# A change to a kernel

A Trainium2 kernel in raw Bass. Each change is traced through the code before it is run; then its result is given, and at the end why.

## The inputs

From the reference program:

~~~python
kernel_name = 'mk_seq_postln_d1_jaxref_r8_4a6538'
_drawn_inputs = setup_inputs
def setup_inputs(seed: int=0):
    np.random.seed(seed)
    _w = jnp.asarray
    def _L0_attn_setup():
        import jax, jax.numpy as jnp
        import numpy as np
        D_MODEL = 128
        NUM_HEADS = 16
        HEAD_DIM = D_MODEL // NUM_HEADS
        MAX_SEQ_LEN = 256
        def _rope_tables(seq_len, head_dim):
            inv_freq = 1.0 / 10000.0 ** (jnp.arange(0, head_dim, 2, dtype=jnp.float32) / head_dim)
            pos = jnp.arange(seq_len, dtype=jnp.float32)
            freqs = jnp.einsum('i,j->ij', pos, inv_freq)
            return (jnp.cos(freqs), jnp.sin(freqs))
        def _apply_rope(x, cos_half, sin_half):
            x_even = x[..., ::2]
            x_odd = x[..., 1::2]
            rot_even = x_even * cos_half - x_odd * sin_half
            rot_odd = x_even * sin_half + x_odd * cos_half
            return jnp.stack([rot_even, rot_odd], axis=-1).reshape(x.shape)
        key = jax.random.key(seed)
        ks = jax.random.split(key, 9)
        B, S = (2, 256)
        glorot = lambda k: jax.random.normal(k, (D_MODEL, D_MODEL), dtype=jnp.float32) * (1.0 / np.sqrt(D_MODEL))
        return {'x': jax.random.normal(ks[0], (B, S, D_MODEL), dtype=jnp.float32), 'wq': glorot(ks[1]), 'bq': jnp.zeros((D_MODEL,), jnp.float32), 'wk': glorot(ks[2]), 'bk': jnp.zeros((D_MODEL,), jnp.float32), 'wv': glorot(ks[3]), 'bv': jnp.zeros((D_MODEL,), jnp.float32), 'wo': glorot(ks[4]), 'bo': jnp.zeros((D_MODEL,), jnp.float32)}
    _L0_attn_in = _L0_attn_setup()
    def _L0_ffn_setup():
        import jax, jax.numpy as jnp
        import numpy as np
        H = 128
        E = 8
        B, S = (4, 256)
        key = jax.random.key(seed)
        k1, k2, k3, k4 = jax.random.split(key, 4)
        x = jax.random.normal(k1, (B, S, H), dtype=jnp.float32)
        wg = jax.random.normal(k2, (H, E), dtype=jnp.float32) * 0.02
        W = jax.random.normal(k3, (E, H, H), dtype=jnp.float32) * 0.02
        b = jax.random.normal(k4, (E, H), dtype=jnp.float32) * 0.02
        return {'x': x, 'wg': wg, 'W': W, 'b': b}
    _L0_ffn_in = _L0_ffn_setup()
    _d = {'L0_attn_x': _L0_attn_in['x'], 'L0_attn_wq': _L0_attn_in['wq'], 'L0_attn_bq': _L0_attn_in['bq'], 'L0_attn_wk': _L0_attn_in['wk'], 'L0_attn_bk': _L0_attn_in['bk'], 'L0_attn_wv': _L0_attn_in['wv'], 'L0_attn_bv': _L0_attn_in['bv'], 'L0_attn_wo': _L0_attn_in['wo'], 'L0_attn_bo': _L0_attn_in['bo'], 'L0_ffn_wg': _L0_ffn_in['wg'], 'L0_ffn_W': _L0_ffn_in['W'], 'L0_ffn_b': _L0_ffn_in['b']}
    _x0 = _d['L0_attn_x']
    _d['L0_attn_x'] = jax.random.normal(jax.random.fold_in(jax.random.key(seed), 1), (16, 256, 128), dtype=_x0.dtype)
    del _x0
    return _d
def setup_inputs(seed=0):
    import zlib
    import numpy as np
    out = dict(_drawn_inputs(seed))
    spreads = {'L0_attn_bq': (0.0, 0.456),
     'L0_attn_bk': (0.0, 0.573),
     'L0_attn_bv': (0.0, 0.1),
     'L0_attn_bo': (0.0, 0.1)}
    factors = {'L0_ffn_b': 8.0}
    for name, (base, spread) in spreads.items():
        noise = np.random.default_rng([zlib.crc32(name.encode()), seed]).standard_normal(out[name].shape)
        drawn = base * np.exp(spread * noise) if base else spread * noise
        out[name] = jnp.asarray(drawn.astype(out[name].dtype))
    for name, factor in factors.items():
        out[name] = (out[name] * factor).astype(out[name].dtype)
    return out
~~~

## The kernel

This version passes the check below. Parts that the changes do not touch are left out, as marked.

~~~python
import numpy as np
import concourse.bass as bass
from concourse import mybir
from contextlib import ExitStack
B, S, D = 16, 256, 128
H, HD = 16, 8
E = 8
TOK_TILES = S // 128
CAPACITY = B * S // E
GROUPS, GH = 4, 4
BLK = 32
NBLK = S // BLK
SCORE_ROWS = GH * 3 * HD
EPS = 1e-5
NEG = -3.0e9
BIG = float(2.0 ** 100)
SCALE = float(1.0 / np.sqrt(np.float32(HD)))
V_PITCH, V_ROW = 160, 640
V_WINDOW = [0, 96, 320, 416]
CHUNKS = [[(j, (2 * h, 2 * h + 1))] for j in range(4) for h in range(2)]
CHUNKS += [[(4, (0, 1, 2, 3))], [(5, (0, 1, 2, 3)), (7, (0, 1, 2, 3))], [(6, (0, 1, 2, 3))]]
NCH = len(CHUNKS)
B_SLOT, PV_SLOT, SLOTS = 2, 3, NCH + 3
EARLY = 2
CONSTS = {}
def _layout():
    at = 0
    for name, w in (("ident", 128), ("before", 128), ("cos", S), ("sin", S), ("mask_a", BLK), ("mask_b", BLK),
                    ("stacked", BLK), ("head_cols", 128), ("head_is", GH), ("tie", E), ("max_sel", H)):
        CONSTS[name] = (at, w)
        at += w
    return at
NCONST = _layout()
def width(j):
    return S - BLK * j
def parts_of(chunk):
    col, out = 0, []
    for j, groups in chunk:
        for g in groups:
            out.append((j, g, col))
            col += width(j)
    return out
def columns_of(chunk):
    return sum(width(j) * len(gs) for j, gs in chunk)
def layer_kernel(nc, x, wq, bq, wk, bk, wv, bv, wo, bo, wg, W, b, const, expert_rows, out):
    f32, fr, bf = mybir.dt.float32, mybir.dt.float32r, mybir.dt.bfloat16
    ALU, ACT, AX = mybir.AluOpType, mybir.ActivationFunctionType, mybir.AxisListType
    x_t = x.rearrange("b (n p) d -> b p n d", p=128)
    out_t = out.rearrange("b (n p) d -> b p n d", p=128)
    shape = [B, 2, GROUPS, GH, 3, HD, S]
    plain = nc.dram_tensor("plain_parts", shape, f32, kind="Internal").ap()
    turned = nc.dram_tensor("turned_parts", shape, f32, kind="Internal").ap()
    with ExitStack() as ctx:
        def sb(name, shape, dt=f32):
            return ctx.enter_context(nc.sbuf_tensor(name, shape, dt))
        def pb(name, shape):
            return ctx.enter_context(nc.psum_tensor(name, shape, f32))
        def sem(name):
            return ctx.enter_context(nc.semaphore(name))
        cst = sb("cst", [128, NCONST])
        def C(name, rows=slice(0, 128)):
            at, w = CONSTS[name]
            return cst[rows, at:at + w]
# ... lines 64 to 70 left out
        PR = 3
# ... lines 72 to 77 left out
        rot_c, rot_s = rot_cs[:, 0], rot_cs[:, 1]
# ... lines 79 to 84 left out
        one, minus_half = sb("one", [1, 128]), sb("minus_half", [128, 2])
# ... lines 86 to 88 left out
        rot = sb("rot", [128, 2, S])
        rot_hi, rot_lo = sb("rot_hi", [128, 2, S], fr), sb("rot_lo", [128, 2, S], fr)
        turn_hi, turn_lo = sb("turn_hi", [128, 2, S], fr), sb("turn_lo", [128, 2, S], fr)
# ... lines 92 to 105 left out
        z1, x1, z2 = sb("z1", [128, 2, 128]), sb("x1", [128, 2, 128]), sb("z2", [128, 2, 128])
        y_sel, y_out = sb("y_sel", [128, 2, 128]), sb("y_out", [128, 2, 128])
        st1, mv1, rs1 = sb("st1", [128, 2, 6]), sb("mv1", [128, 2, 2]), sb("rs1", [128, 2])
        st2, mv2, rs2 = sb("st2", [128, 2, 6]), sb("mv2", [128, 2, 2]), sb("rs2", [128, 2])
# ... lines 110 to 115 left out
        seen = sb("seen", [128, E], bf)
        kept, n_kept, gate_kept = sb("kept", [128, 2, E]), sb("n_kept", [128, 2]), sb("gate_kept", [128, 2])
        route = sb("route", [128, S], fr)
        ps_a = [pb(f"ps_a{i}", [128, 512]) for i in range(2)]
        ps_b = [pb(f"ps_b{i}", [128, 512]) for i in range(2)]
        ps_pv = pb("ps_pv", [128, 2, S])
        ps_m = pb("ps_m", [128, 2, 512])
        ps_n = pb("ps_n", [128, 512])
        ps_log = ps_n[:, 0:4 * E].rearrange("p (t w e) -> p t w e", t=2, w=2)
        ps_loc = ps_n[:, 32:32 + 2 * E].rearrange("p (t e) -> p t e", t=2)
        ps_route = ps_n[0:E, 64:64 + S]
        names = """w_loaded c_loaded x_loaded res_loaded parts_written aops_loaded0 aops_loaded1 bops_loaded0 bops_loaded1 maxrows_loaded stored
            xt_ready qk_ready v_ready a_ready b_ready pv_ready y_ready x1t_ready logits_ready loc_ready
            ex_ready moe_ready w_ps_ready
            xh_done exp_done x1h_done egate_done maxrows_done
            a_taken xl_done roped v_done max_done widened parted den_done normed pv_copied z1_done st1_done mv1_done rs1_done
            x1_done x1l_done logits_done top_done below_done gate_sum gate_done rank_done first_done chosen_done kept_done nkept_done
            gk_done route_done moe_taken z2_done st2_done mv2_done rs2_done out_done
            ve1_done ve2_done turnhi_done turnlo_done vrows_done rot_done rothi_done rotlo_done xb_done chosenbf_done seen_done
            ready_dve ready_pool ready_act swapped split_hi w_dve""".split()
        s_ = {n: sem(n) for n in names}
        def after(eng, name, t, per=1, k=0):
            n = t * per + k
            if isinstance(n, int):
                n = min(n, B * per)
                if n <= 0:
                    return
            eng.wait_ge(s_[name], n)
        def of_seq(v, t):
            return v[t] if isinstance(t, int) else v[bass.ds(t, 1)].squeeze(0)
        def diag_block(t, g, j):
            return t[:, g, :, :].rearrange("p h x -> p (h x)")[:, j:GH * S:NBLK]
        def has(t):
            return not isinstance(t, int) or 0 <= t < B
        def maxima_at(slot, a, b):
            if slot < NCH - EARLY:
                return (b, slot + EARLY) if has(b) else (None, 0)
            if slot >= SLOTS - EARLY:
                return (a, slot - (SLOTS - EARLY)) if has(a) else (None, 0)
            return None, 0
        block = ctx.enter_context(nc.Block())
        def all_steps(eng, step):
            for s in range(-1, 3):
                step(s, s % 2, lambda o: (s + o) // 2)
            with eng.Fori(0, (B - 4) // 2) as u:
                for k in range(2):
                    step(u * 2 + (3 + k), (3 + k) % 2, lambda o: u + (3 + k + o) // 2)
            for s in range(B - 1, B + 2):
                step(s, s % 2, lambda o: (s + o) // 2)
        N_WEIGHT_DMAS = 12
        PARTS_WRITTEN = 12 * 16
        @block.sync
        def _(sp):
            sp.dma_start(cst[:, :], const).then_inc(s_["c_loaded"], 16)
            w = s_["w_loaded"]
            for i, a in ((0, wq), (2, wk), (4, wv)):
                sp.dma_start(w_in[:, i, :], a).then_inc(w, 16)
            for i, a in ((0, bq), (2, bk), (4, bv), (5, bo)):
                sp.dma_start(bias_rows[:, i, :], a.rearrange("(o n) -> o n", o=1)).then_inc(w, 16)
            sp.dma_start(wo_in[:, :], wo).then_inc(w, 16)
            sp.dma_start(wg_in[:, :], wg).then_inc(w, 16)
            sp.dma_start(w_exp[:, :, :], W.rearrange("e f h -> f e h")).then_inc(w, 16)
            sp.dma_start(b_row[:, :], b.rearrange("(o e) f -> o (e f)", o=1)).then_inc(w, 16)
            sp.wait_ge(s_["ready_pool"], 1)
            sp.dma_start(rows_in[0:E, :], expert_rows).then_inc(w, 16)
            def step(s, p, half):
                a, b, c, d, e = s + 1, s, s - 1, s - 2, s - 3
                q = 1 - p
                if has(a):
                    after(sp, "xt_ready", a)
                    sp.dma_start(x_in[:, :, :], of_seq(x_t, a)).then_inc(s_["x_loaded"], 16)
                if has(d):
                    after(sp, "xb_done", d)
                    sp.dma_start(x_res[:, :, :], of_seq(x_t, d)).then_inc(s_["res_loaded"], 16)
                if has(b):
                    after(sp, "pv_ready", b - 2, NCH, NCH)
                    kp, qp = of_seq(turned, b)[1], of_seq(plain, b)[0]
                    sp.dma_start(q_plain[p][0:SCORE_ROWS, :, :].bitcast(f32), qp.rearrange("g h t d x -> (h t d) g x"))\
                        .then_inc(s_[f"bops_loaded{p}"], 16)
                    for hl in range(GH):
                        sp.dma_start(k_diag[p][24 * hl:24 * hl + 24, :, hl, :].bitcast(f32),
                                     kp[:, hl].rearrange("g t d x -> (t d) g x")).then_inc(s_[f"bops_loaded{p}"], 16)
                if has(e):
                    after(sp, "out_done", e, 1, 1)
                    sp.dma_start(of_seq(out_t, e), y_out[:, :, :]).then_inc(s_["stored"], 16)
                if has(a):
                    for name, src, dst, taus in (("rothi_done", rot_hi, plain, ((0, 1), (1, 2))),
                                                  ("rotlo_done", rot_lo, plain, ((2,), (0,))),
                                                  ("turnhi_done", turn_hi, turned, ((0, 1), (1, 2))),
                                                  ("turnlo_done", turn_lo, turned, ((2,), (0,)))):
                        after(sp, name, a, 1, 1)
                        for qk in range(2):
                            for tau in taus[qk]:
                                sp.dma_start(of_seq(dst, a)[qk, :, :, tau].rearrange("g h d x -> (g h) d x"),
                                             src[:, qk, :].bitcast(f32)).then_inc(s_["parts_written"], 16)
                    after(sp, "parts_written", a, PARTS_WRITTEN, PARTS_WRITTEN)
                    qp, kp = of_seq(turned, a)[0], of_seq(plain, a)[1]
                    after(sp, "a_ready", a - 2, NCH, NCH)
                    sp.dma_start(k_plain[q][0:SCORE_ROWS, :, :].bitcast(f32), kp.rearrange("g h t d x -> (h t d) g x"))\
                        .then_inc(s_[f"aops_loaded{q}"], 16)
                    for hl in range(GH):
                        sp.dma_start(q_diag[q][24 * hl:24 * hl + 24, :, hl, :].bitcast(f32),
                                     qp[:, hl].rearrange("g t d x -> (t d) g x")).then_inc(s_[f"aops_loaded{q}"], 16)
            all_steps(sp, step)
            after(sp, "out_done", B - 1, 1, 1)
            sp.dma_start(of_seq(out_t, B - 1), y_out[:, :, :]).then_inc(s_["stored"], 16)
            sp.wait_ge(s_["stored"], 16 * B)
        @block.gpsimd
        def _(pool):
            def inverse_deviation(mv, rs, n, d):
                after(pool, f"mv{n}_done", d, 2, 2)
                pool.nop(nofuse=True)
                pool.tensor_scalar(rs[:, :], mv[:, :, 1], EPS, None, ALU.add).then_inc(s_[f"ve{n}_done"], 1)
                after(pool, f"ve{n}_done", d, 1, 1)
                pool.tensor_tensor(rs[:, :], rs[:, :], minus_half[:, :], ALU.pow).then_inc(s_[f"rs{n}_done"], 1)
            pool.memset(minus_half[:, :], -0.5)
            pool.memset(rows_in[:, :], 0.0).then_inc(s_["ready_pool"], 1)
            for p in range(2):
                pool.memset(q_diag[p][:, :, :, :].bitcast(f32), 0.0)
                pool.memset(k_diag[p][:, :, :, :].bitcast(f32), 0.0)
                pool.memset(k_plain[p][:, :, :].bitcast(f32), 0.0)
                pool.memset(q_plain[p][:, :, :].bitcast(f32), 0.0).then_inc(s_["ready_pool"], 1)
            pool.memset(seen[:, :], 0.0).then_inc(s_["ready_pool"], 1)
            def step(s, p, half):
                a, b, c, d, e = s + 1, s, s - 1, s - 2, s - 3
                if has(e):
                    inverse_deviation(mv2, rs2, 2, e)
                if has(d):
                    after(pool, "res_loaded", d, 16, 16)
                    after(pool, "z1_done", d)
                    pool.tensor_tensor(x_bias[:, :, :], x_res[:, :, :],
                                       out_bias[:, :].unsqueeze(1).broadcast_to([128, 2, 128]), ALU.add)\
                        .then_inc(s_["xb_done"], 1)
                    inverse_deviation(mv1, rs1, 1, d)
                if has(a):
                    after(pool, "roped", a, 1, 1)
                    pool.tensor_tensor(rot[:, :, :], rot_c[:, :, :], rot_s[:, :, :], ALU.add).then_inc(s_["rot_done"], 1)
                    after(pool, "rot_done", a, 1, 1)
                    after(pool, "parts_written", a, PARTS_WRITTEN)
                    pool.nop(nofuse=True)
                    pool.tensor_copy(rot_hi[:, :, :], rot[:, :, :]).then_inc(s_["rothi_done"], 1)
                    after(pool, "rothi_done", a, 1, 1)
                    pool.tensor_tensor(rot_lo[:, :, :], rot[:, :, :], rot_hi[:, :, :].bitcast(f32), ALU.subtract)\
                        .then_inc(s_["rotlo_done"], 1)
                if has(b):
                    after(pool, "vrows_done", b, 1, 1)
                    after(pool, "pv_ready", b - 2, NCH, NCH)
                    if has(a):
                        after(pool, "rotlo_done", a, 1, 1)
                    elif has(d):
                        after(pool, "rs1_done", d, 1, 1)
                    pool.nop(nofuse=True)
                    for jj in range(4):
                        for hl in range(GH):
                            dst = v_diag[p][BLK * hl:BLK * hl + BLK, jj:NBLK:4, :].rearrange("p t (g c) -> p t g c", c=V_PITCH)
                            src = v_rows[BLK * jj:BLK * jj + BLK, :, :].rearrange("p t (g c) -> p t g c", g=GROUPS)
                            last = pool.tensor_copy(dst[:, :, :, HD * hl:HD * hl + HD], src[:, :, :, HD * hl:HD * hl + HD])
                    last.then_inc(s_["v_done"], 1)
                    after(pool, "v_done", b, 1, 1)
                if has(d):
                    after(pool, "loc_ready", d, 1, 1)
                    for t in range(TOK_TILES):
                        pool.tensor_tensor(seen[:, :], seen[:, :], chosen[:, t, :], ALU.add).then_inc(s_["seen_done"], 1)
                        after(pool, "seen_done", d, 2, t + 1)
            pool.wait_ge(s_["w_dve"], 6)
            all_steps(pool, step)
            inverse_deviation(mv2, rs2, 2, B - 1)
        @block.scalar
        def _(act):
            act.wait_ge(s_["c_loaded"], 16)
            act.wait_ge(s_["ready_pool"], 3)
            for p in range(2):
                for g in range(GROUPS):
                    last = act.activation(
                        k_diag[p][SCORE_ROWS:128, g, :, :],
                        C("max_sel", slice(SCORE_ROWS, 128))[:, GH * g:GH * g + GH].unsqueeze(2).broadcast_to([32, GH, S]),
                        ACT.Copy)
                last.then_inc(s_["ready_act"], 1)
            def step(s, p, half):
                a, b, c, d = s + 1, s, s - 1, s - 2
                q = 1 - p
                for slot in range(SLOTS):
                    k = slot - B_SLOT
                    if has(c) and 0 <= k < NCH:
                        n = columns_of(CHUNKS[k])
                        after(act, "b_ready", c, NCH, k + 1)
                        after(act, "pv_ready", c, NCH, k + 1 - PR)
                        act.activation(probs[:, k % PR, 0:n], ps_b[k % 2][:, 0:n], ACT.Exp, scale=SCALE)\
                            .then_inc(s_["exp_done"], 1)
                    if slot == 1 and has(a):
                        after(act, "xt_ready", a, 1, 1)
                        after(act, "v_ready", a - 2, 1, 1)
                        act.activation(xt_hi[q][:, :], ps_m[:, 1, 0:S], ACT.Copy).then_inc(s_["xh_done"], 1)
                    if slot == 6 and has(d):
                        after(act, "x1t_ready", d, 1, 1)
                        act.activation(x1t_hi[:, :], ps_n[:, 0:S], ACT.Copy).then_inc(s_["x1h_done"], 1)
                    if slot == 8 and has(b):
                        after(act, "v_ready", b, 1, 1)
                        after(act, "v_done", b)
                        act.activation(v_rows[:, :, :], ps_m[:, 0, 0:256].rearrange("p (t c) -> p t c", t=2), ACT.Copy)\
                            .then_inc(s_["vrows_done"], 1)
                    if slot in (7, 9) and has(a):
                        src, dst, n, m = (rot_hi, turn_hi, "rothi_done", "turnhi_done") if slot == 7 else \
                            (rot_lo, turn_lo, "rotlo_done", "turnlo_done")
                        after(act, n, a, 1, 1)
                        after(act, "parts_written", a, PARTS_WRITTEN)
                        act.activation(dst[:, :, :].rearrange("p i (r j) -> p i j r", j=NBLK),
                                       src[:, :, :].bitcast(f32).rearrange("p i (j r) -> p i j r", j=NBLK), ACT.Copy)\
                            .then_inc(s_[m], 1)
                    if slot == 12 and has(b):
                        after(act, "ex_ready", b, 1, 1)
                        after(act, "maxrows_loaded", b, 16)
                        for i in range(4):
                            last = act.activation(max_rows[:, :].rearrange("m (i2 i r) -> m i i2 r", i2=2, i=4)[:, i],
                                                  ps_n[32 * i:32 * i + 32, 0:2 * BLK].rearrange("m (i2 r) -> m i2 r", i2=2),
                                                  ACT.Copy)
                        last.then_inc(s_["maxrows_done"], 1)
                        after(act, "maxrows_done", b, 1, 1)
                        after(act, "pv_ready", b - 2, NCH, NCH)
                        act.dma_start(q_plain[p][SCORE_ROWS:128, :, :].bitcast(f32),
                                      max_rows[:, :].bitcast(f32).unsqueeze(1).broadcast_to([32, GROUPS, S]))\
                            .then_inc(s_["maxrows_loaded"], 16)
                    if slot == 13 and has(c):
                        after(act, "pv_ready", c, NCH, NCH)
                        after(act, "normed", c, 2)
                        act.activation(pv_sums[:, :, :], ps_pv[:, :, :], ACT.Copy).then_inc(s_["pv_copied"], 1)
                    if slot == 9 and has(d):
                        after(act, "below_done", d, 1, 1)
                        act.activation(e_gate[:, :, :], below[:, :, :], ACT.Exp).then_inc(s_["egate_done"], 1)
            all_steps(act, step)
        @block.vector
        def _(dve):
# ... lines 348 to 352 left out
            dve.wait_ge(s_["ready_dve"], 2)
            dve.wait_ge(s_["c_loaded"], 16)
            for p in range(2):
                for g in range(GROUPS):
# ... lines 357 to 362 left out
            dve.tensor_copy(before_bf[:, :], C("before")).then_inc(s_["w_dve"], 1)
            dve.wait_ge(s_["w_loaded"], 16 * N_WEIGHT_DMAS)
            for i in (0, 2):
                for t, rows in ((w_in, 128), (bias_rows, 1)):
                    src, dst = (t[0:rows, i + o, :].rearrange("p (m two) -> p m two", two=2) for o in (0, 1))
                    dve.tensor_scalar(dst[:, :, 0], src[:, :, 1], -1.0, None, ALU.mult)
                    last = dve.tensor_copy(dst[:, :, 1], src[:, :, 0])
            last.then_inc(s_["swapped"], 1)
            dve.wait_ge(s_["swapped"], 1)
            dve.tensor_copy(w_hi[:, :, :], w_in[:, :, :])
# ... lines 373 to 391 left out
            dve.tensor_copy(out_bias[:, :], ps_n[:, 0:128]).then_inc(s_["w_dve"], 1)
            def norm_stats(z, st, mv, n, d):
                for t in range(2):
                    dve.bn_stats(st[:, t, :], z[:, t, :]).then_inc(s_[f"st{n}_done"], 1)
                for t in range(2):
                    after(dve, f"st{n}_done", d, 2, t + 1)
                    dve.nop(nofuse=True)
                    dve.bn_aggr(mv[:, t, :], st[:, t, :]).then_inc(s_[f"mv{n}_done"], 1)
            def invert(c, t):
                tok = slice(128 * t, 128 * t + 128)
                after(dve, "pv_copied", c, 1, 1)
                dve.reciprocal(inv_den[:, :, tok], pv_sums[:, :, tok]).then_inc(s_["den_done"], 1)
            def normalise(c, t):
                tok = slice(128 * t, 128 * t + 128)
                if t == 0:
                    after(dve, "y_ready", c)
                after(dve, "den_done", c, 2, t + 1)
                for g in range(GROUPS):
                    gp, at = g // 2, 64 * (g % 2)
                    last = dve.tensor_tensor(attn[32 * g:32 * g + 32, tok], pv_sums[at:at + 32, gp, tok],
                                             inv_den[at + 32:at + 64, gp, tok], ALU.mult)
                last.then_inc(s_["normed"], 1)
            def output(e):
                after(dve, "rs2_done", e, 1, 1)
                after(dve, "stored", e, 16)
                for t in range(2):
                    last = dve.tensor_scalar(y_out[:, t, :], z2[:, t, :], mv2[:, t, 0:1], rs2[:, t:t + 1],
                                             ALU.subtract, ALU.mult)
                last.then_inc(s_["out_done"], 1)
            def step(s, p, half):
                a, b, c, d, e = s + 1, s, s - 1, s - 2, s - 3
                q = 1 - p
                for slot in range(SLOTS):
                    t, k = maxima_at(slot, a, b)
                    if t is not None:
# ... lines 427 to 430 left out
                        for j, gs in CHUNKS[k]:
                            n = len(gs) * width(j)
                            last = dve.tensor_reduce(row_max[:, NBLK - 1 - j, gs[0]:gs[-1] + 1],
                                                     ps_a[k % 2][:, col:col + n].rearrange("p (g x) -> p g x", g=len(gs)),
                                                     AX.X, ALU.max)
                            col += n
                        last.then_inc(s_["a_taken"], 1)
                    if slot == 0 and has(e):
                        after(dve, "z2_done", e, 2, 2)
                        norm_stats(z2, st2, mv2, 2, e)
                    if slot in (0, 2) and has(d):
                        invert(d, slot // 2)
                    if slot in (1, 3) and has(d):
                        normalise(d, slot // 2)
                    if slot == 2 and has(e):
                        output(e)
                    if slot == 1 and has(a):
                        after(dve, "xh_done", a, 1, 1)
                        dve.tensor_tensor(xt_lo[q][:, :], ps_m[:, 1, 0:S], xt_hi[q][:, :].bitcast(f32), ALU.subtract)\
                            .then_inc(s_["xl_done"], 1)
                    if slot == 4 and has(d):
                        after(dve, "y_ready", d, 1, 1)
                        after(dve, "xb_done", d, 1, 1)
                        dve.tensor_tensor(z1[:, :, :], ps_n[:, 0:2 * 128].rearrange("p (t f) -> p t f", t=2),
                                          x_bias[:, :, :], ALU.add).then_inc(s_["z1_done"], 1)
                        after(dve, "z1_done", d, 1, 1)
                        norm_stats(z1, st1, mv1, 1, d)
                    if slot == 5 and has(d):
                        after(dve, "rs1_done", d, 1, 1)
                        for t in range(2):
                            dve.tensor_scalar(x1[:, t, :], z1[:, t, :], mv1[:, t, 0:1], rs1[:, t:t + 1],
                                              ALU.subtract, ALU.mult).then_inc(s_["x1_done"], 1)
                    if slot == 4 and has(a):
                        after(dve, "qk_ready", a, 1, 1)
                        after(dve, "rot_done", a)
                        for i in range(2):
                            dve.scalar_tensor_tensor(out=rot_c[:, i, :], in0=ps_m[:, 0, S * i:S * i + S],
                                                     scalar=bias_cols[:, 2 * i:2 * i + 1], in1=C("cos"),
                                                     op0=ALU.add, op1=ALU.mult)
                            last = dve.scalar_tensor_tensor(out=rot_s[:, i, :], in0=ps_m[:, 1, S * i:S * i + S],
                                                            scalar=bias_cols[:, 2 * i + 1:2 * i + 2], in1=C("sin"),
                                                            op0=ALU.add, op1=ALU.mult)
                        last.then_inc(s_["roped"], 1)
                    if slot == 7 and has(d):
                        after(dve, "x1h_done", d, 1, 1)
                        dve.tensor_tensor(x1t_lo[:, :], ps_n[:, 0:S], x1t_hi[:, :].bitcast(f32), ALU.subtract)\
                            .then_inc(s_["x1l_done"], 1)
                    if slot == 8 and has(d):
                        after(dve, "logits_ready", d, 1, 1)
                        dve.tensor_reduce(logits[:, :, :], ps_log.rearrange("p t w e -> p t e w"), AX.X, ALU.add)\
                            .then_inc(s_["logits_done"], 1)
                        after(dve, "logits_done", d, 1, 1)
# ... lines 483 to 487 left out
                        dve.scalar_tensor_tensor(out=rank[:, :, :], in0=below[:, :, :], scalar=0.0,
                                                 in1=C("tie").unsqueeze(1).broadcast_to([128, 2, E]),
                                                 op0=ALU.is_ge, op1=ALU.mult).then_inc(s_["rank_done"], 1)
                        after(dve, "rank_done", d, 1, 1)
                        dve.tensor_reduce(first[:, :], rank[:, :, :], AX.X, ALU.max).then_inc(s_["first_done"], 1)
# ... lines 493 to 498 left out
                    if slot == 10 and has(d):
                        after(dve, "egate_done", d, 1, 1)
                        dve.tensor_reduce(e_sum[:, :], e_gate[:, :, :], AX.X, ALU.add).then_inc(s_["gate_sum"], 1)
                        after(dve, "gate_sum", d, 1, 1)
                        dve.reciprocal(gate[:, :], e_sum[:, :]).then_inc(s_["gate_done"], 1)
# ... lines 504 to 508 left out
                        after(dve, "route_done", d, 1, 1)
                        dve.tensor_reduce(n_kept[:, :], kept[:, :, :], AX.X, ALU.add).then_inc(s_["nkept_done"], 1)
                        after(dve, "nkept_done", d, 1, 1)
                        dve.tensor_tensor(gate_kept[:, :], n_kept[:, :], gate[:, :], ALU.mult).then_inc(s_["gk_done"], 1)
                    if slot == 9 and has(b):
                        after(dve, "a_taken", b, NCH, NCH)
                        dve.tensor_tensor(max_wide[:, :, :].rearrange("p i (g h) -> p (i g) h", g=GROUPS),
                                          row_max[:, :, :].rearrange("p i g -> p (i g)").unsqueeze(2).broadcast_to([128, NBLK * GROUPS, GH]),
                                          C("head_is").unsqueeze(1).broadcast_to([128, NBLK * GROUPS, GH]), ALU.mult)\
                            .then_inc(s_["widened"], 1)
                        after(dve, "widened", b, 1, 1)
# ... lines 520 to 522 left out
                                          ALU.subtract).then_inc(s_["parted"], 1)
                    if slot in (12, 13) and has(d):
                        t = slot - 12
                        after(dve, "moe_ready", d, 2, t + 1)
                        dve.tensor_reduce(y_sel[:, t, :], ps_m[:, :, :].rearrange("p a (e f) -> p f (a e)", e=4),
                                          AX.X, ALU.max).then_inc(s_["moe_taken"], 1)
                        after(dve, "moe_taken", d, 2, t + 1)
                        after(dve, "gk_done", d, 1, 1)
                        dve.scalar_tensor_tensor(out=z2[:, t, :], in0=y_sel[:, t, :], scalar=gate_kept[:, t:t + 1],
                                                 in1=x1[:, t, :], op0=ALU.mult, op1=ALU.add).then_inc(s_["z2_done"], 1)
            all_steps(dve, step)
            after(dve, "z2_done", B - 1, 2, 2)
            norm_stats(z2, st2, mv2, 2, B - 1)
            output(B - 1)
        @block.tensor
        def _(pe):
            pe.wait_ge(s_["w_dve"], 2)
            for i in range(5):
                mm = pe.matmul(ps_n[:, i:i + 1], bias_rows[0:1, i, :], one[0:1, 0:1], start=(i == 0), stop=True, skip_group_check=True)
            mm.then_inc(s_["w_ps_ready"], 1)
            for e in range(E):
                mm = pe.transpose(ps_m[:, e // 4, 128 * (e % 4):128 * (e % 4) + 128], w_exp[:, e, :], C("ident"))
            mm.then_inc(s_["w_ps_ready"], 1)
            pe.wait_ge(s_["w_dve"], 4)
            pe.matmul(ps_n[:, 0:128], bv_wide[:, :], wo_in[:, :], start=True, stop=False)
            pe.matmul(ps_n[:, 0:128], one[0:1, :], bias_rows[0:1, 5, :], start=False, stop=True).then_inc(s_["w_ps_ready"], 1)
            pe.wait_ge(s_["w_dve"], 6)
            pe.wait_ge(s_["ready_pool"], 4)
            pe.wait_ge(s_["ready_act"], 2)
            pe.wait_ge(s_["w_loaded"], 16 * N_WEIGHT_DMAS)
            def three(out, st, mv, start, stop):
                (sh, sl), (mh, ml) = st, mv
                pe.matmul(out, sh, mh, start=start, stop=False, skip_group_check=True)
                pe.matmul(out, sh, ml, start=False, stop=False, skip_group_check=True)
                return pe.matmul(out, sl, mh, start=False, stop=stop, skip_group_check=True)
            def masks(dst, chunk, rows, at_end):
                col = 0
                for j, gs in chunk:
                    n = len(gs) * width(j)
                    v = dst[:, col:col + n].rearrange("p (g x) -> p g x", g=len(gs))
                    v = v[:, :, width(j) - BLK:width(j)] if at_end else v[:, :, 0:BLK]
                    mm = pe.matmul(v, ident_bf[:, :], rows[:, :].unsqueeze(1).broadcast_to([128, len(gs), BLK]),
                                   start=False, stop=True, skip_group_check=True)
                    col += n
                return mm
            def step(s, p, half):
                a, b, c, d = s + 1, s, s - 1, s - 2
                q = 1 - p
                for slot in range(SLOTS):
# ... lines 572 to 582 left out
                    if t is not None:
# ... lines 584 to 587 left out
                        for i, (j, g, col) in enumerate(parts_of(CHUNKS[k])):
                            pe.matmul(ps_a[k % 2][:, col:col + width(j)], diag_block(q_diag[at], g, NBLK - 1 - j),
                                      k_plain[at][:, g, 0:width(j)], start=(i == 0), stop=False, skip_group_check=True)
                        masks(ps_a[k % 2], CHUNKS[k], mask_a_bf, True).then_inc(s_["a_ready"], 1)
                    k = slot - PV_SLOT
                    if has(c) and 0 <= k < NCH:
# ... lines 594 to 683 left out
    def put(name, v, rows=slice(0, 128)):
        at, w = CONSTS[name]
        c[rows, at:at + w] = v
# ... lines 687 to 704 left out
_INS = ['L0_attn_x', 'L0_attn_wq', 'L0_attn_bq', 'L0_attn_wk', 'L0_attn_bk', 'L0_attn_wv', 'L0_attn_bv', 'L0_attn_wo',
        'L0_attn_bo', 'L0_ffn_wg', 'L0_ffn_W', 'L0_ffn_b']
def kernel(**inputs):
# ... lines 708 to 718 left out
    for name, a in arrays.items():
        args.append(nc.dram_tensor(name, a.shape, _mybir.dt.from_np(a.dtype), kind="ExternalInput").ap())
    args.append(nc.dram_tensor("out_0_dram", (B, S, D), _mybir.dt.float32, kind="ExternalOutput").ap())
# ... lines 722 to 725 left out
~~~

## The check

Each version is built for the chip and then run in the instruction-level simulator with its race detector on. The run must end, and the outputs must be finite and agree with the reference within bounds. A version can fail by a data race, a semaphore race, a deadlock, NaN or inf, wrong values, a read of memory that it has not written, or a refusal by the build. The simulator fills memory that was never written with NaN and refuses most reads of bytes that still belong to an earlier tile.

## Change 1, to the kernel above

~~~diff
--- before.py
+++ after.py
@@ -124,7 +124,7 @@
         ps_log = ps_n[:, 0:4 * E].rearrange("p (t w e) -> p t w e", t=2, w=2)
         ps_loc = ps_n[:, 32:32 + 2 * E].rearrange("p (t e) -> p t e", t=2)
         ps_route = ps_n[0:E, 64:64 + S]
-        names = """w_loaded c_loaded x_loaded res_loaded parts_written aops_loaded0 aops_loaded1 bops_loaded0 bops_loaded1 maxrows_loaded stored
+        names = """w_loaded c_loaded x_loaded res_loaded a_parts_written b_parts_written aops_loaded0 aops_loaded1 bops_loaded0 bops_loaded1 maxrows_loaded stored
             xt_ready qk_ready v_ready a_ready b_ready pv_ready y_ready x1t_ready logits_ready loc_ready
             ex_ready moe_ready w_ps_ready
             xh_done exp_done x1h_done egate_done maxrows_done
@@ -141,6 +141,9 @@
                 if n <= 0:
                     return
             eng.wait_ge(s_[name], n)
+        def parts_free(eng, a):
+            after(eng, "a_parts_written", a, PARTS_WRITTEN)
+            after(eng, "b_parts_written", a, PARTS_WRITTEN)
         def of_seq(v, t):
             return v[t] if isinstance(t, int) else v[bass.ds(t, 1)].squeeze(0)
         def diag_block(t, g, j):
@@ -163,7 +166,8 @@
             for s in range(B - 1, B + 2):
                 step(s, s % 2, lambda o: (s + o) // 2)
         N_WEIGHT_DMAS = 12
-        PARTS_WRITTEN = 12 * 16
+        PARTS_WRITTEN = 6 * 16
+        Q_HI, Q_LO, K_HI, K_LO = (0, 1), (2,), (1, 2), (0,)
         @block.sync
         def _(sp):
             sp.dma_start(cst[:, :], const).then_inc(s_["c_loaded"], 16)
@@ -189,26 +193,29 @@
                     sp.dma_start(x_res[:, :, :], of_seq(x_t, d)).then_inc(s_["res_loaded"], 16)
                 if has(b):
                     after(sp, "pv_ready", b - 2, NCH, NCH)
+                    after(sp, "b_parts_written", b, PARTS_WRITTEN, PARTS_WRITTEN)
+                    sp.nop(nofuse=True)
                     kp, qp = of_seq(turned, b)[1], of_seq(plain, b)[0]
                     sp.dma_start(q_plain[p][0:SCORE_ROWS, :, :].bitcast(f32), qp.rearrange("g h t d x -> (h t d) g x"))\
                         .then_inc(s_[f"bops_loaded{p}"], 16)
                     for hl in range(GH):
                         sp.dma_start(k_diag[p][24 * hl:24 * hl + 24, :, hl, :].bitcast(f32),
                                      kp[:, hl].rearrange("g t d x -> (t d) g x")).then_inc(s_[f"bops_loaded{p}"], 16)
-                if has(e):
-                    after(sp, "out_done", e, 1, 1)
-                    sp.dma_start(of_seq(out_t, e), y_out[:, :, :]).then_inc(s_["stored"], 16)
                 if has(a):
-                    for name, src, dst, taus in (("rothi_done", rot_hi, plain, ((0, 1), (1, 2))),
-                                                  ("rotlo_done", rot_lo, plain, ((2,), (0,))),
-                                                  ("turnhi_done", turn_hi, turned, ((0, 1), (1, 2))),
-                                                  ("turnlo_done", turn_lo, turned, ((2,), (0,)))):
-                        after(sp, name, a, 1, 1)
-                        for qk in range(2):
-                            for tau in taus[qk]:
-                                sp.dma_start(of_seq(dst, a)[qk, :, :, tau].rearrange("g h d x -> (g h) d x"),
-                                             src[:, qk, :].bitcast(f32)).then_inc(s_["parts_written"], 16)
-                    after(sp, "parts_written", a, PARTS_WRITTEN, PARTS_WRITTEN)
+                    def write(src, dst, qk, taus, name, done):
+                        after(sp, done, a, 1, 1)
+                        sp.nop(nofuse=True)
+                        for tau in taus:
+                            sp.dma_start(of_seq(dst, a)[qk, :, :, tau].rearrange("g h d x -> (g h) d x"),
+                                         src[:, qk, :].bitcast(f32)).then_inc(s_[name], 16)
+                    write(rot_hi, plain, 1, K_HI, "a_parts_written", "rothi_done")
+                    write(turn_hi, turned, 0, Q_HI, "a_parts_written", "turnhi_done")
+                    write(rot_lo, plain, 1, K_LO, "a_parts_written", "rotlo_done")
+                    write(turn_lo, turned, 0, Q_LO, "a_parts_written", "turnlo_done")
+                    write(rot_hi, plain, 0, Q_HI, "b_parts_written", "rothi_done")
+                    write(rot_lo, plain, 0, Q_LO, "b_parts_written", "rotlo_done")
+                    after(sp, "a_parts_written", a, PARTS_WRITTEN, PARTS_WRITTEN)
+                    sp.nop(nofuse=True)
                     qp, kp = of_seq(turned, a)[0], of_seq(plain, a)[1]
                     after(sp, "a_ready", a - 2, NCH, NCH)
                     sp.dma_start(k_plain[q][0:SCORE_ROWS, :, :].bitcast(f32), kp.rearrange("g h t d x -> (h t d) g x"))\
@@ -216,6 +223,12 @@
                     for hl in range(GH):
                         sp.dma_start(q_diag[q][24 * hl:24 * hl + 24, :, hl, :].bitcast(f32),
                                      qp[:, hl].rearrange("g t d x -> (t d) g x")).then_inc(s_[f"aops_loaded{q}"], 16)
+                    write(turn_hi, turned, 1, K_HI, "b_parts_written", "turnhi_done")
+                    write(turn_lo, turned, 1, K_LO, "b_parts_written", "turnlo_done")
+                if has(e):
+                    after(sp, "out_done", e, 1, 1)
+                    sp.nop(nofuse=True)
+                    sp.dma_start(of_seq(out_t, e), y_out[:, :, :]).then_inc(s_["stored"], 16)
             all_steps(sp, step)
             after(sp, "out_done", B - 1, 1, 1)
             sp.dma_start(of_seq(out_t, B - 1), y_out[:, :, :]).then_inc(s_["stored"], 16)
@@ -238,8 +251,6 @@
             pool.memset(seen[:, :], 0.0).then_inc(s_["ready_pool"], 1)
             def step(s, p, half):
                 a, b, c, d, e = s + 1, s, s - 1, s - 2, s - 3
-                if has(e):
-                    inverse_deviation(mv2, rs2, 2, e)
                 if has(d):
                     after(pool, "res_loaded", d, 16, 16)
                     after(pool, "z1_done", d)
@@ -248,13 +259,8 @@
                         .then_inc(s_["xb_done"], 1)
                     inverse_deviation(mv1, rs1, 1, d)
                 if has(a):
-                    after(pool, "roped", a, 1, 1)
-                    pool.tensor_tensor(rot[:, :, :], rot_c[:, :, :], rot_s[:, :, :], ALU.add).then_inc(s_["rot_done"], 1)
-                    after(pool, "rot_done", a, 1, 1)
-                    after(pool, "parts_written", a, PARTS_WRITTEN)
-                    pool.nop(nofuse=True)
-                    pool.tensor_copy(rot_hi[:, :, :], rot[:, :, :]).then_inc(s_["rothi_done"], 1)
                     after(pool, "rothi_done", a, 1, 1)
+                    parts_free(pool, a)
                     pool.tensor_tensor(rot_lo[:, :, :], rot[:, :, :], rot_hi[:, :, :].bitcast(f32), ALU.subtract)\
                         .then_inc(s_["rotlo_done"], 1)
                 if has(b):
@@ -272,6 +278,8 @@
                             last = pool.tensor_copy(dst[:, :, :, HD * hl:HD * hl + HD], src[:, :, :, HD * hl:HD * hl + HD])
                     last.then_inc(s_["v_done"], 1)
                     after(pool, "v_done", b, 1, 1)
+                if has(e):
+                    inverse_deviation(mv2, rs2, 2, e)
                 if has(d):
                     after(pool, "loc_ready", d, 1, 1)
                     for t in range(TOK_TILES):
@@ -314,14 +322,18 @@
                         after(act, "v_done", b)
                         act.activation(v_rows[:, :, :], ps_m[:, 0, 0:256].rearrange("p (t c) -> p t c", t=2), ACT.Copy)\
                             .then_inc(s_["vrows_done"], 1)
-                    if slot in (7, 9) and has(a):
-                        src, dst, n, m = (rot_hi, turn_hi, "rothi_done", "turnhi_done") if slot == 7 else \
-                            (rot_lo, turn_lo, "rotlo_done", "turnlo_done")
-                        after(act, n, a, 1, 1)
-                        after(act, "parts_written", a, PARTS_WRITTEN)
-                        act.activation(dst[:, :, :].rearrange("p i (r j) -> p i j r", j=NBLK),
-                                       src[:, :, :].bitcast(f32).rearrange("p i (j r) -> p i j r", j=NBLK), ACT.Copy)\
-                            .then_inc(s_[m], 1)
+                    if slot == 5 and has(a):
+                        after(act, "rot_done", a, 1, 1)
+                        parts_free(act, a)
+                        act.activation(rot_hi[:, :, :], rot[:, :, :], ACT.Copy).then_inc(s_["rothi_done"], 1)
+                        act.activation(turn_hi[:, :, :].rearrange("p i (r j) -> p i j r", j=NBLK),
+                                       rot[:, :, :].rearrange("p i (j r) -> p i j r", j=NBLK), ACT.Copy)\
+                            .then_inc(s_["turnhi_done"], 1)
+                    if slot == 6 and has(a):
+                        after(act, "rotlo_done", a, 1, 1)
+                        act.activation(turn_lo[:, :, :].rearrange("p i (r j) -> p i j r", j=NBLK),
+                                       rot_lo[:, :, :].bitcast(f32).rearrange("p i (j r) -> p i j r", j=NBLK), ACT.Copy)\
+                            .then_inc(s_["turnlo_done"], 1)
                     if slot == 12 and has(b):
                         after(act, "ex_ready", b, 1, 1)
                         after(act, "maxrows_loaded", b, 16)
@@ -411,6 +423,14 @@
                     last = dve.tensor_tensor(attn[32 * g:32 * g + 32, tok], pv_sums[at:at + 32, gp, tok],
                                              inv_den[at + 32:at + 64, gp, tok], ALU.mult)
                 last.then_inc(s_["normed"], 1)
+            def add_experts(e):
+                for t in range(2):
+                    after(dve, "moe_taken", e, 2, t + 1)
+                    after(dve, "gk_done", e, 1, 1)
+                    last = dve.scalar_tensor_tensor(out=z2[:, t, :], in0=y_sel[:, t, :], scalar=gate_kept[:, t:t + 1],
+                                                    in1=x1[:, t, :], op0=ALU.mult, op1=ALU.add)
+                last.then_inc(s_["z2_done"], 1)
+                after(dve, "z2_done", e, 1, 1)
             def output(e):
                 after(dve, "rs2_done", e, 1, 1)
                 after(dve, "stored", e, 16)
@@ -435,14 +455,15 @@
                                                      AX.X, ALU.max)
                             col += n
                         last.then_inc(s_["a_taken"], 1)
-                    if slot == 0 and has(e):
-                        after(dve, "z2_done", e, 2, 2)
-                        norm_stats(z2, st2, mv2, 2, e)
                     if slot in (0, 2) and has(d):
                         invert(d, slot // 2)
                     if slot in (1, 3) and has(d):
                         normalise(d, slot // 2)
-                    if slot == 2 and has(e):
+                    if slot == 3 and has(e):
+                        add_experts(e)
+                    if slot == 6 and has(e):
+                        norm_stats(z2, st2, mv2, 2, e)
+                    if slot == 9 and has(e):
                         output(e)
                     if slot == 1 and has(a):
                         after(dve, "xh_done", a, 1, 1)
@@ -462,7 +483,6 @@
                                               ALU.subtract, ALU.mult).then_inc(s_["x1_done"], 1)
                     if slot == 4 and has(a):
                         after(dve, "qk_ready", a, 1, 1)
-                        after(dve, "rot_done", a)
                         for i in range(2):
                             dve.scalar_tensor_tensor(out=rot_c[:, i, :], in0=ps_m[:, 0, S * i:S * i + S],
                                                      scalar=bias_cols[:, 2 * i:2 * i + 1], in1=C("cos"),
@@ -471,6 +491,10 @@
                                                             scalar=bias_cols[:, 2 * i + 1:2 * i + 2], in1=C("sin"),
                                                             op0=ALU.add, op1=ALU.mult)
                         last.then_inc(s_["roped"], 1)
+                        after(dve, "roped", a, 1, 1)
+                        after(dve, "rotlo_done", a)
+                        after(dve, "turnhi_done", a)
+                        dve.tensor_tensor(rot[:, :, :], rot_c[:, :, :], rot_s[:, :, :], ALU.add).then_inc(s_["rot_done"], 1)
                     if slot == 7 and has(d):
                         after(dve, "x1h_done", d, 1, 1)
                         dve.tensor_tensor(x1t_lo[:, :], ps_n[:, 0:S], x1t_hi[:, :].bitcast(f32), ALU.subtract)\
@@ -526,12 +550,8 @@
                         after(dve, "moe_ready", d, 2, t + 1)
                         dve.tensor_reduce(y_sel[:, t, :], ps_m[:, :, :].rearrange("p a (e f) -> p f (a e)", e=4),
                                           AX.X, ALU.max).then_inc(s_["moe_taken"], 1)
-                        after(dve, "moe_taken", d, 2, t + 1)
-                        after(dve, "gk_done", d, 1, 1)
-                        dve.scalar_tensor_tensor(out=z2[:, t, :], in0=y_sel[:, t, :], scalar=gate_kept[:, t:t + 1],
-                                                 in1=x1[:, t, :], op0=ALU.mult, op1=ALU.add).then_inc(s_["z2_done"], 1)
             all_steps(dve, step)
-            after(dve, "z2_done", B - 1, 2, 2)
+            add_experts(B - 1)
             norm_stats(z2, st2, mv2, 2, B - 1)
             output(B - 1)
         @block.tensor
~~~

### Trace

1. Hunks in order, no judgement:
 - `parts_written` becomes `a_parts_written` and `b_parts_written`. `parts_free` waits on both. `PARTS_WRITTEN` becomes 96.
 - SP: a `b_parts_written` wait precedes the b loads. The twelve part writes are reordered and split. The store of `e` moves to the step's end.
 - Pool: the `rot` add and the `rot_hi` copy leave, `rot_lo` gains `parts_free`, and the `mv2`/`rs2` work moves after the `v_diag` copies.
 - ACT: `rot_hi` and `turn_hi` at slot 5, `turn_lo` at slot 6.
 - DVE: `add_experts` at slot 3, z2 statistics at slot 6, `output` at slot 9, the `rot` add at slot 4. `z2_done` counts one per sequence. The tail calls `add_experts(B - 1)`.

2. Counts of part writes. `a_parts_written` gets plain k taus (1,2), turned q (0,1), plain k (0), turned q (2): 6 DMAs, 96. `b_parts_written` gets plain q (0,1), (2), turned k (1,2), (0): 6 DMAs, 96. The old tuples gave hi q (0,1), hi k (1,2), lo q (2), lo k (0), which is the same mapping. The a loads read `turned[0]` and `plain[1]`, all counted by a. The b loads read `turned[1]` and `plain[0]`, all counted by b. Every DRAM read has its own full count.

3. Can a wait on these counters be met by the wrong increments? For a=0 at s=-1, SP waits a≥96 after issuing exactly 96. At s=0, b=0, it waits b≥96 before issuing any b write of sequence 1. At s=7 (a=8, b=7) the waits are b≥768 and later a≥864. The last are b≥1536 at s=15 and a≥1536 at s=14. `parts_free(a)` waits 96a. Pool may run it while the k hi writes of `a` already increment the a counter, but SP reached 96a itself before issuing those, and `rothi_done` follows ACT's identical wait. The b counter cannot advance before `rotlo_done(a)`, because SP's `rot_lo` write stands ahead. Partial completions cannot stand in for missing ones. The Trainium skill's DMA page warns about two in-flight transfers sharing a semaphore; each threshold here equals the total issued at the moment it matters.

4. Buffers of the split. `rot_hi` and `turn_hi` (a) are written by ACT after `parts_free(a)`, so all DMA reads of a-1 have landed. Pool's old read of `rot_hi` ended with `rotlo_done(a-1)`, which precedes SP's lo writes and so the counters. `rot_lo` (a) waits `rothi_done(a)` and the counters; ACT's earlier read of it ended before `turnlo_done(a-1)`, which SP's last b write waited for. `turn_lo` at slot 6 comes after ACT's own slot 5 wait, plus `rotlo_done`.

5. Who still reads `rot` when DVE overwrites it? Readers are ACT's two copies and pool's subtraction. DVE waits `rotlo_done` ≥ a and `turnhi_done` ≥ a. `rotlo_done(a-1)` implies `rothi_done(a-1)`, so all three readers are finished. The RAW from `rot_c`, `rot_s` is covered by `after(dve, "roped", a, 1, 1)`.

6. The removed `after(dve, "rot_done", a)` protected `rot_c` and `rot_s` from pool's read. The reader is now DVE. Between the add for a-1 and the rewrite for a, DVE takes maxima of a-1 at slots 12 and 13. Those depend on `a_ready`, on the loaded operands, on the part writes, on `rothi_done(a-1)` and so on `rot_done(a-1)`. The overwrite is ordered beyond queue order, assuming the left-out lines before the reduction hold the `a_ready` and operand waits.

7. Operands and values. An ACT Copy from f32 into an `fr` tile already makes `xt_hi`. `turn_hi` is now rounded from `rot` by the same engine and function that round `rot_hi`, so their bits match; `turn_lo` comes from `rot_lo`. Shapes are [128,2,256] with the same (j r) rearrangement. The DVE add has SBUF inputs starting at partition 0. None touches PSUM from pool.

8. Experts. For d=0 at s=2, slots 12 and 13 write `y_sel[:,0]` and `y_sel[:,1]`; at s=3, slot 3, e=0 waits `moe_taken` ≥1, ≥2 and `gk_done` ≥1. Does `x1` still hold sequence 0? DVE rewrites it at slot 5 of that step, two slots later, after `z2_done`≥1. `gate_kept` is rewritten after slot 8 and `y_sel` at 12. At s=10, e=7 waits moe 15, 16 and z2 8. At s=17 e=14; the tail does 15 with moe 31, 32 and z2 16. No printed wait uses the old count of two.

9. Statistics. `norm_stats(e)` at slot 6 follows `z2_done(e)` inside `add_experts`. `mv2` from e-1 was read by pool before `rs2_done(e-1)`, which `output(e-1)` awaited. Pool rewrites `rs2` only after `mv2_done` of e, which DVE issues after `output(e-1)`. In the tail, pool's final `inverse_deviation` meets the final `norm_stats`. `y_out` is guarded by `stored` ≥ 16e.

10. Is there a cycle? DVE slot 9 `output(e)` needs pool's `rs2_done(e)`; pool first needs mv1 (DVE slot 4), `rothi_done(a)` (ACT slot 5, from DVE slot 4), `vrows_done(b)` (ACT slot 8) and `mv2_done` (DVE slot 6). ACT slot 6 needs `x1t_ready` (from DVE slot 5) and `rotlo_done(a)`, which pool gives before its v work. ACT slot 8 needs `v_ready(b)` from PE, whose issue place is left out; printed DVE work ahead of slot 9 covers `roped` and every maxima reduction up to k=10, so nothing printed points back to slot 9.

11. SP at the end of step s waits `out_done(e)` from DVE slot 9, and nothing printed before slot 9 needs SP's next step: `x_res(d)` and the b loads are issued at the head, the a loads before the store. The `b_parts_written` wait uses writes issued in the previous step. `stored` for e-1 was issued one step earlier. At s=15 to 17, `has(a)` is false and only stores remain.

12. Pool order. `seen` now follows the `rs2` work, which previously headed the step and tied DVE slot 2 to pool's earlier `seen` read of `chosen`. Does that leave `chosen` exposed? DVE still waits `rs1_done(d)` at slot 5, which pool issues after finishing the previous step's `seen_done` waits, before the gate work at slot 8 and later.

13. Names and limits. `parts_free` reads `PARTS_WRITTEN` when called, after its assignment. One semaphore is added to about 85, below the 256 on the core, of which some are reserved. No tile is added. Three waits before the DVE add have a precedent in the four waits at the tensor block's start.

14. Weighing. The riskiest new access is DVE overwriting `rot` while ACT and pool may read it, closed by `after(dve, "rotlo_done", a)` with `after(dve, "turnhi_done", a)`. Second is the late read of `x1`, closed by slot 3 preceding slot 5 with `after(dve, "z2_done", e, 1, 1)` between them. The residual risk is a cycle through PE's unseen place for `v_ready`. The forecast is a pass.

Verdict before the run: it passes the check (chance of passing: 86 in 100).

### Result

The version passed the check.

## Why change 1 passed

A near version failed with a data race:

~~~text
RaceCondition: Serialization hazard (Pool instruction with Q7 core 2 writing SBUF partitions 32-47 then Pool instruction with Q7 core 0 writing SBUF partitions 32-47): the earlier instruction is Pool instruction #366 and engine Pool is only synchronized with Pool instructions through #365 when the current instruction issues; two Q7 cores both reading, or both writing, the same 16 SBUF partitions at the same time can corrupt data and hang the Pool engine (seen on trn2 hardware). Make the Pool engine wait for the earlier instruction's completion before it issues the current one.
Earlier instruction:
[cut]
~~~

From that version to this one:

~~~diff
--- before.py
+++ after.py
@@ -259,6 +259,4 @@
                         .then_inc(s_["xb_done"], 1)
                     inverse_deviation(mv1, rs1, 1, d)
-                if has(e):
-                    inverse_deviation(mv2, rs2, 2, e)
                 if has(a):
                     after(pool, "rothi_done", a, 1, 1)
@@ -281,4 +279,6 @@
                     last.then_inc(s_["v_done"], 1)
                     after(pool, "v_done", b, 1, 1)
+                if has(e):
+                    inverse_deviation(mv2, rs2, 2, e)
                 if has(d):
                     after(pool, "loc_ready", d, 1, 1)
~~~

The easiest place to break was the moved `inverse_deviation(mv2, rs2, 2, e)` on Pool. The near version puts it after the `mv1` work and before `if has(a)`. At s=15, a=16 is absent while b=15, d=13 and e=12 exist, so the only printed wait on Pool's own work between the `mv2` work and the `v_diag` copies is `after(pool, "rs1_done", d, 1, 1)`. It does not cover the `pow` that raises `rs2_done`. That `pow` starts at partition 0, so core 2 writes partitions 32-47; the copy with hl=1 starts at 32, so core 0 writes them. The message names those cores and partitions. Its #366 is likely this `pow`, and #365 the `tensor_scalar` covered by the `ve2_done` wait.

In this version the `mv2` work follows `after(pool, "v_done", b, 1, 1)`, so the copies are complete before it starts. At s=15 the last Pool compute before the copies is the `rs1` `pow`, which the `elif` wait covers. In every other step with b, a exists too, and `after(pool, "rotlo_done", a, 1, 1)` covers the last one.

The deciding rule, that two cores must not both write the same 16 partitions at once, comes from the message. The GPSIMD page's warning that consecutive Pool instructions are no barrier between cores agrees. Behaviour on a chip is not run.

The trace in hindsight. The forecast was right, but no step decided the real risk. Step 12 looked at Pool's new order only for `chosen`, and never at start partitions or at the waits before the `v_diag` copies; step 14 named `rot` as riskiest. Step 11 is false: "At s=15 to 17, has(a) is false and only stores remain". At s=15 SP still issues the b loads for b=15, and `x_res` loads go out for d=13, 14 and 15. Step 13's "about 85" semaphores recounts to 80 before the change and 81 after it. The counts of 96, 768, 864 and 1536 hold, as do those of step 8. Step 6 rested on the left-out waits before the reduction and step 10 on PE's unseen `v_ready` place; the pass settles both for the simulator.

To carry over. When Pool work is moved, check at the steps where `has(a)` or `has(e)` changes that each neighbour with another start partition waits for the instruction directly before it, since a wait on an earlier one, here `rs1_done`, does not cover it.
